# Moving the gather index conversion from the Activation engine to the Pool engine, one column at a time

A Trainium2 kernel in raw Bass, reviewed for correctness before it was run.

## The reference

~~~python
import numpy as np
import jax
import jax.numpy as jnp
def _softmax(x, axis=-1):
    return jax.nn.softmax(x, axis=axis)
def _gelu(x):
    return jax.nn.gelu(x, approximate=True)
def _silu(x):
    return jax.nn.silu(x)
def _sigmoid(x):
    return jax.nn.sigmoid(x)
def _layernorm(x, axis=-1, eps=1e-05):
    m = jnp.mean(x, axis=axis, keepdims=True)
    v = jnp.var(x, axis=axis, keepdims=True)
    return (x - m) / jnp.sqrt(v + eps)
def _scatter_add(tgt, idx, src, axis=0):
    return tgt.at[idx].add(src)
def _segment_sum(src, seg, n):
    return jax.ops.segment_sum(src, seg, n)
kernel_name = 'mk_gnn_resnorm_d2_gnn_r32_095706'
def setup_inputs(seed: int=0):
    np.random.seed(seed)
    _w = jnp.asarray
    def _rec_inputs():
        import jax
        import jax.numpy as jnp
        _gk = jax.random.key(seed)
        x = -2.644e-07 + 0.002 * jax.random.normal(jax.random.fold_in(_gk, 1), (15625, 64), jnp.float32)
        src = jax.random.randint(jax.random.fold_in(_gk, 2), (250000,), 0, 15625, jnp.int32)
        dst = jnp.minimum((15625 * jax.random.uniform(jax.random.fold_in(_gk, 3), (250000,)) ** 2.0).astype(jnp.int32), 499999)
        _o = jnp.argsort(dst, stable=True)
        src = src[_o]
        dst = dst[_o]
        edge_weight = jax.random.uniform(jax.random.fold_in(_gk, 13), (250000,), jnp.float32, 0.0, 0.999999)
        return (x, src, dst, edge_weight)
    x, src, dst, edge_weight = _rec_inputs()
    def _L0_gnn_setup():
        import jax, jax.numpy as jnp
        import numpy as np
        N_USERS = 9375
        N_ITEMS = 6250
        N = N_USERS + N_ITEMS
        E = 1250000
        DIM = 64
        N_LAYERS = 3
        key = jax.random.key(seed)
        k1, k2, k3 = jax.random.split(key, 3)
        bound = float(np.sqrt(6.0 / (N + DIM)))
        embedding = jax.random.uniform(k1, (N, DIM), dtype=jnp.float32, minval=-bound, maxval=bound)
        edge_index = jax.random.randint(k2, (2, E), 0, N, dtype=jnp.int64)
        edge_weight = jax.random.uniform(k3, (E,), dtype=jnp.float32)
        return {'embedding': embedding, 'edge_index': edge_index, 'edge_weight': edge_weight}
    _L0_gnn_all = _L0_gnn_setup()
    _L0_gnn_in = {k: v for k, v in _L0_gnn_all.items() if k in ()}
    del _L0_gnn_all
    def _L1_gnn_setup():
        import jax, jax.numpy as jnp
        import numpy as np
        N_NODES = 50000
        N_EDGES = 25000
        IN_FEATS = 64
        H_FEATS = 64
        def _sage_conv(h, src, dst, W_self, W_neigh, b, n_nodes):
            agg = jax.ops.segment_sum(h[src], dst, num_segments=n_nodes)
            deg = jax.ops.segment_sum(jnp.ones_like(dst, dtype=h.dtype), dst, num_segments=n_nodes)
            agg = agg / jnp.maximum(deg, 1.0)[:, None]
            return h @ W_self + agg @ W_neigh + b
        key = jax.random.key(seed)
        ks = jax.random.split(key, 8)
        x = jax.random.normal(ks[0], (N_NODES, IN_FEATS), dtype=jnp.float32)
        src = jax.random.randint(ks[1], (N_EDGES,), 0, N_NODES, dtype=jnp.int64)
        dst = jax.random.randint(ks[2], (N_EDGES,), 0, N_NODES, dtype=jnp.int64)
        s1 = 1.0 / np.sqrt(IN_FEATS)
        s2 = 1.0 / np.sqrt(H_FEATS)
        W_self1 = jax.random.normal(ks[3], (IN_FEATS, H_FEATS), dtype=jnp.float32) * s1
        W_neigh1 = jax.random.normal(ks[4], (IN_FEATS, H_FEATS), dtype=jnp.float32) * s1
        b1 = jnp.zeros((H_FEATS,), dtype=jnp.float32)
        W_self2 = jax.random.normal(ks[5], (H_FEATS, H_FEATS), dtype=jnp.float32) * s2
        W_neigh2 = jax.random.normal(ks[6], (H_FEATS, H_FEATS), dtype=jnp.float32) * s2
        b2 = jnp.zeros((H_FEATS,), dtype=jnp.float32)
        return {'x': x, 'src': src, 'dst': dst, 'W_self1': W_self1, 'W_neigh1': W_neigh1, 'b1': b1, 'W_self2': W_self2, 'W_neigh2': W_neigh2, 'b2': b2}
    _L1_gnn_all = _L1_gnn_setup()
    _L1_gnn_in = {k: v for k, v in _L1_gnn_all.items() if k in ('W_self1', 'W_neigh1', 'b1', 'W_self2', 'W_neigh2', 'b2')}
    del _L1_gnn_all
    return {'x': x, 'src': src, 'dst': dst, 'edge_weight': edge_weight, 'L1_gnn_W_self1': _L1_gnn_in['W_self1'], 'L1_gnn_W_neigh1': _L1_gnn_in['W_neigh1'], 'L1_gnn_b1': _L1_gnn_in['b1'], 'L1_gnn_W_self2': _L1_gnn_in['W_self2'], 'L1_gnn_W_neigh2': _L1_gnn_in['W_neigh2'], 'L1_gnn_b2': _L1_gnn_in['b2']}
def reference(x, src, dst, edge_weight, L1_gnn_W_self1, L1_gnn_W_neigh1, L1_gnn_b1, L1_gnn_W_self2, L1_gnn_W_neigh2, L1_gnn_b2):
    import jax
    import jax.numpy as jnp
    def _L0_gnn_ref(embedding, edge_index, edge_weight):
        import jax, jax.numpy as jnp
        import numpy as np
        N_USERS = 9375
        N_ITEMS = 6250
        N = N_USERS + N_ITEMS
        E = 1250000
        DIM = 64
        N_LAYERS = 3
        row, col = (edge_index[0], edge_index[1])
        x = embedding
        acc = embedding
        for _ in range(N_LAYERS):
            msgs = edge_weight[:, None] * x[row]
            x = jax.ops.segment_sum(msgs, col, num_segments=N)
            acc = acc + x
        return acc / jnp.float32(N_LAYERS + 1)
    def _L1_gnn_ref(x, src, dst, W_self1, W_neigh1, b1, W_self2, W_neigh2, b2):
        import jax, jax.numpy as jnp
        import numpy as np
        N_NODES = 50000
        N_EDGES = 25000
        IN_FEATS = 64
        H_FEATS = 64
        def _sage_conv(h, src, dst, W_self, W_neigh, b, n_nodes):
            agg = jax.ops.segment_sum(h[src], dst, num_segments=n_nodes)
            deg = jax.ops.segment_sum(jnp.ones_like(dst, dtype=h.dtype), dst, num_segments=n_nodes)
            agg = agg / jnp.maximum(deg, 1.0)[:, None]
            return h @ W_self + agg @ W_neigh + b
        n = x.shape[0]
        h = _sage_conv(x, src, dst, W_self1, W_neigh1, b1, n)
        h = jax.nn.relu(h)
        h = _sage_conv(h, src, dst, W_self2, W_neigh2, b2, n)
        return h
    edge_index = jnp.stack([src, dst])
    x = _layernorm(x + _L0_gnn_ref(x, edge_index, edge_weight), axis=-1)
    x = _layernorm(x + _L1_gnn_ref(x, src, dst, L1_gnn_W_self1, L1_gnn_W_neigh1, L1_gnn_b1, L1_gnn_W_self2, L1_gnn_W_neigh2, L1_gnn_b2), axis=-1)
    return x
_drawn_inputs = setup_inputs
def setup_inputs(seed=0):
    import zlib
    import numpy as np
    out = dict(_drawn_inputs(seed))
    spreads = {'L1_gnn_b1': (0.0, 0.1), 'L1_gnn_b2': (0.0, 0.1)}
    factors = {}
    for name, (base, spread) in spreads.items():
        noise = np.random.default_rng([zlib.crc32(name.encode()), seed]).standard_normal(out[name].shape)
        drawn = base * np.exp(spread * noise) if base else spread * noise
        out[name] = jnp.asarray(drawn.astype(out[name].dtype))
    for name, factor in factors.items():
        out[name] = (out[name] * factor).astype(out[name].dtype)
    return out
~~~

## The kernel before

This version passed the check below.

Parts that the change does not touch are left out, as marked.

~~~python
from contextlib import ExitStack
import numpy as np
import concourse.bass as bass
from concourse import mybir
F32 = mybir.dt.float32
I32 = mybir.dt.int32
U16 = mybir.dt.uint16
BF16 = mybir.dt.bfloat16
ALU = mybir.AluOpType
ACT = mybir.ActivationFunctionType
AX = mybir.AxisListType
P = 128
N, D, E = 15625, 64, 250000
LIGHT, SAGE = 3, 2
LAYERS = LIGHT + SAGE
EPS = 1e-5
SB = 2
BN = SB * P
NB = -(-N // BN)
G = NB * SB
WHOLE = N // P
NPAD = G * P
ROWS = -(-E // P)
FULL = E // P
LAST = E - FULL * P
CH = 16
EXTRAS, HEAD = 64, 128
ITEMS = ROWS + EXTRAS
CHUNKS = ITEMS // CH
TAIL = ITEMS - CHUNKS * CH
SETS = -(-ITEMS // P)
SLOTS = SETS * P
RING = 128
RCH = RING // CH
IDX = 4
HOTS = 8
LOOKAHEAD = 4
BANKS = 4
LOADS = 4
COUNT_P, COUNT_F = 125, E // 125
COUNTS = EXTRAS + 2
DVE_COUNTS = 40
EXTRAS_AT = 6
BUFS = 4
NOWHERE = 1 << 20
DB = 4
STEPS = G // DB
Q = 4
LEAD = 6
PART = [0, 48, 88, 112, G]
assert HEAD == P and EXTRAS == P // 2 and NB - 1 <= EXTRAS and HEAD % CH == 0
assert CHUNKS % 2 == 0 and 0 < TAIL < LOOKAHEAD and TAIL % 2 == 0 and EXTRAS_AT < RCH
assert CHUNKS == 4 * STEPS + 2 and STEPS % 2 == 1 and CHUNKS == 4 * (STEPS - 1) + LEAD
XNODES = 3
TOTAL = 2
def used(q):
    return sum(CH if c < CHUNKS else TAIL for c in range(q, CHUNKS + 1, RCH)) * 16
def build_program(nc, x, src, dst, edge_weight, w_self1, w_neigh1, b1, w_self2, w_neigh2, b2, out):
    table = [x] + [nc.dram_tensor(f"table{l}", (NPAD, D), F32, kind="Internal").ap() for l in range(1, LAYERS)]
    table_p = [None] + [t.rearrange("(p g) d -> p g d", p=P) for t in table[1:]]
    edges = nc.dram_tensor("edges", (ROWS, 3 * P), I32, kind="Internal").ap()
    edges_a = edges.rearrange("r (a e) -> r a e", a=3)
    by_block = nc.dram_tensor("by_block", (3 * E, 1), I32, kind="Internal").ap()
    by_block_a = by_block.rearrange("(a e) o -> a (e o)", a=3)
    ctx = ExitStack()
    with ctx:
        def sb(name, shape, dt=F32):
            return ctx.enter_context(nc.sbuf_tensor(name, shape, dt))
        def ps(name, shape, dt=F32):
            return ctx.enter_context(nc.psum_tensor(name, shape, dt))
        def sem(name):
            return ctx.enter_context(nc.semaphore(name))
        nodes = sb("nodes", [P, 4, G, D])
        degree = sb("degree", [P, G])
        src_t = sb("src_t", [P, SLOTS], U16)
        edge_t = sb("edge_t", [P, SLOTS, 2])
        item_regs = sb("item_regs", [1, SLOTS], U16)
        index = sb("index", [P, IDX, CH], I32)
        edge_c = sb("edge_c", [P, 2, CH, 2])
        msg = sb("msg", [P, RING, D + 1])
        hot = sb("hot", [P, HOTS, BN])
# ... lines 82 to 93 left out
        starts = sb("starts", [P, NB])
        block_of = sb("block_of", [P, SETS], I32)
        first_dst = sb("first_dst", [P, SETS])
        regs_f = sb("regs_f", [P, SETS])
        lane_i = sb("lane_i", [EXTRAS, 1], I32)
        lane_first = sb("lane_first", [EXTRAS, 1])
# ... lines 100 to 109 left out
        iota_i = turned[:, 1, 0:BN].bitcast(I32)
        regs_i = turned[0:SETS, 1, BN:BN + P // 2].bitcast(U16)
        room = nodes[:, 1, :, :].rearrange("p g d -> p (g d)")
        dst_i = room[0:COUNT_P, 0:COUNT_F].bitcast(I32)
# ... lines 114 to 120 left out
        at += 3 * P
        src_x = room[:, at:at + SLOTS // 2].bitcast(U16)
        assert at + SLOTS // 2 <= G * D
        rows = nodes[:, 0, :, :].rearrange("p g d -> p (g d)")[:, 0:3 * SLOTS].bitcast(I32).rearrange(
            "p (a k e) -> p a k e", a=3, k=SETS)
        src_rows = rows[:, 0, :, :].rearrange("p k e -> p (k e)")
        src_f, low, high = (nodes[:, XNODES, :, :].rearrange("p g d -> p (g d)")[:, n * SLOTS:(n + 1) * SLOTS] for n in range(3))
        low, high = low.bitcast(I32), high.bitcast(I32)
        dst_rel = nodes[:, TOTAL, :, :].rearrange("p g d -> p (g d)")[:, 0:SLOTS].rearrange("p (k e) -> p k e", k=SETS)
        extra_f = nodes[0:EXTRAS, TOTAL, :, :].rearrange("p g d -> p (g d)")[:, SLOTS:SLOTS + 5 * P].rearrange("p (a e) -> p a e", a=5)
        next_dst = sb("next_dst", [COUNT_P, 1], I32)
        falls = sb("falls", [P, 2])
        unsorted_i = sb("unsorted_i", [1, 1], I32)
        before = hot[:, 0, 0:P]
        reached = hot[:, 1, 0:NB + 1]
        inside = hot[:, 2, 0:NB]
# ... lines 137 to 150 left out
        dve_chain = sem("dve_chain")
        src_split, src_done, src_T, src_tab = (sem(n) for n in ("src_split", "src_done", "src_T", "src_tab"))
        falls_set, falls_sum, order_known, next_in = (sem(n) for n in ("falls_set", "falls_sum", "order_known", "next_in"))
        before_set, sort_chain, sort_count, edge_in, inside_set, ranked, placed, row_sorted, resorted = (
# ... lines 155 to 190 left out
        def each_row(eng, body):
            with eng.Fori(0, FULL) as r:
                body(r, P)
            body(FULL, LAST)
        @block.sync
        def _(sp):
            sp.dma_start(dst_i, dst.rearrange("(p f) -> p f", p=COUNT_P)).then_inc(dst_in, 16)
            sp.dma_start(next_dst[0:COUNT_P - 1, :], dst.rearrange("(p f) -> p f", p=COUNT_P)[1:COUNT_P, 0:1],
                         allow_slow_non_contiguous=True).then_inc(next_in, 16)
            def load_rows(a, list_, signal):
                head = min(HEAD, P)
                sp.dma_start(rows[:, a, 0, :], list_[0:head * P].rearrange("(p e) -> p e", e=P)).then_inc(signal, 16)
                sp.dma_start(rows[EXTRAS:P, a, 1, :], list_[HEAD * P:(HEAD + P - EXTRAS) * P].rearrange("(p e) -> p e", e=P)).then_inc(signal, 16)
                r0, r1 = 2 * P - EXTRAS, (SETS - 1) * P - EXTRAS
                sp.dma_start(rows[:, a, 2:SETS - 1, :], list_[r0 * P:r1 * P].rearrange("(k p e) -> p k e", p=P, e=P)).then_inc(signal, 16)
                sp.dma_start(rows[0:FULL - r1, a, SETS - 1, :], list_[r1 * P:FULL * P].rearrange("(r e) -> r e", e=P)).then_inc(signal, 16)
                sp.dma_start(rows[FULL - r1:FULL - r1 + 1, a, SETS - 1, 0:LAST],
                             list_[FULL * P:E].rearrange("(r e) -> r e", r=1)).then_inc(signal, 16)
            lists = (src, dst, edge_weight.bitcast(I32))
# ... lines 210 to 218 left out
            sp.dma_start(edges_a[FULL:ROWS, :, :], tail).then_inc(edges_out, 16)
            with if_unsorted(sp):
                def load(r, n):
                    for a, arr in enumerate((src, dst, edge_weight.bitcast(I32))):
                        sp.wait_ge(row_sorted, r + 1)
                        at = bass.ds(r * P, n)
                        sp.dma_start(edge_e[0:n, a:a + 1], arr[at].rearrange("(p o) -> p o", o=1)).then_inc(edge_in, 16)
                each_row(sp, load)
# ... lines 227 to 233 left out
                sp.wait_ge(resorted, 16 * 21)
            sp.wait_ge(src_T, 2 * SETS // 4)
            sp.wait_ge(pads_set, 7)
            sp.dma_start(nodes[:, XNODES, 0:WHOLE, :], x[0:WHOLE * P, :].rearrange("(g p) d -> p g d", p=P)).then_inc(x_in, 16)
# ... lines 238 to 245 left out
            for l in range(LAYERS):
                for q in range(Q):
                    if l == LIGHT - 1:
                        sp.wait_ge(normed, q + 1)
                        sp.dma_start(table_p[LIGHT][:, PART[q]:PART[q + 1], :],
                                     nodes[:, TOTAL, PART[q]:PART[q + 1], :]).then_inc(layer_in, 16)
                    if l == LIGHT:
                        sp.wait_ge(hidden_ready, PART[q + 1] // DB)
                        sp.dma_start(table_p[LIGHT + 1][:, PART[q]:PART[q + 1], :],
                                     nodes[:, XNODES, PART[q]:PART[q + 1], :]).then_inc(layer_in, 16)
                    if l == LIGHT + 1:
                        sp.wait_ge(normed, Q + q + 1)
                        g0, g1 = PART[q], min(PART[q + 1], WHOLE)
# ... lines 259 to 264 left out
        def _(pool):
            for a, fill in enumerate((0, NOWHERE, 0)):
                pool.memset(rows[0:EXTRAS, a, 1, :], 0).then_inc(pads_set, 1)
                pool.memset(rows[:, a, SETS - 1, :], fill).then_inc(pads_set, 1)
            for a, fill in enumerate((0, NOWHERE, 0)):
                pool.memset(tail[:, a, :], fill).then_inc(tail_set, 1)
            pool.memset(nodes[:, XNODES, WHOLE:G, :], 0.0).then_inc(pads_set, 1)
            pool.iota(iota_i, [[1, BN]], base=0, channel_multiplier=0).then_inc(iota_set, 1)
            pool.memset(ident[:, :], 0.0).then_inc(ident_set, 1)
            pool.wait_ge(ident_set, 1)
            pool.affine_select(out=ident[:, :], in_=ident[:, :], compare_op=ALU.not_equal, fill=1.0, base=0,
                               pattern=[[-1, P]], channel_multiplier=1).then_inc(ident_set, 1)
            pool.iota(block_i[:, :], [[BN, NB]], base=0, channel_multiplier=0).then_inc(item_set, 1)
            pool.iota(lane_i[:, :], [[1, 1]], base=1, channel_multiplier=1).then_inc(item_set, 1)
            with if_unsorted(pool):
                pool.memset(before, 0.0).then_inc(before_set, 1)
                pool.wait_ge(before_set, 1)
                pool.affine_select(out=before, in_=before, compare_op=ALU.is_ge, fill=1.0, base=0,
                                   pattern=[[-1, P]], channel_multiplier=1).then_inc(before_set, 1)
                pool.sem_inc(row_sorted, 1)
                def scatter(r, n):
                    pool.wait_ge(placed, r + 1)
                    pool.sem_inc(paced, 1)
                    for a in range(3):
                        pool.indirect_dma_start(by_block, bass.IndirectOffsetOnAxis(place_i[0:n, a:a + 1], axis=0),
                                                edge_e[0:n, a:a + 1], None).then_inc(scattered[a], 16)
                    for a in range(3):
                        pool.wait_ge(scattered[a], r * 16 + 16)
                    pool.sem_inc(row_sorted, 1)
                each_row(pool, scatter)
                pool.wait_ge(resorted, 16 * 21)
            def gather_chunk(layer, c, q, first=False, n=CH):
                pool.wait_ge(idx_ready, c + (layer * (CHUNKS + 1) + 1))
                if not first:
                    pool.wait_ge(items_done, c * CH + (layer * ITEMS + CH - RING + HOTS))
                    pool.sem_inc(paced, 1)
                for j in range(n):
                    pool.indirect_dma_start(msg[:, q * CH + j, 0:D], None, table[layer],
                                            bass.IndirectOffsetOnAxis(index[:, q % IDX, j:j + 1], axis=0)
                                            ).then_inc(landed[q], 16)
            for l in range(LAYERS):
                if l:
                    pool.wait_ge(layer_in, l * Q * 16)
                for q in range(RCH):
                    if l == 0 and q == EXTRAS_AT:
                        pool.wait_ge(edges_out, 64)
                        pool.wait_ge(extra_known, 1)
                        pool.sem_inc(paced, 1)
                        pool.indirect_dma_start(extra, None, edges, bass.IndirectOffsetOnAxis(extra_row[:, :], axis=0)).then_inc(extra_in, 16)
                    gather_chunk(l, q, q, first=True)
                with pool.Fori(1, CHUNKS // RCH) as turn:
                    for q in range(RCH):
                        gather_chunk(l, turn * RCH + q, q)
                for c in range(CHUNKS // RCH * RCH, CHUNKS):
                    gather_chunk(l, c, c % RCH)
                gather_chunk(l, CHUNKS, CHUNKS % RCH, n=TAIL)
                if l >= LIGHT:
                    half = l - LIGHT
                    if half == 0:
                        pool.wait_ge(degrees_known, 1)
                    pool.wait_ge(bank_free, (l + 1) * ITEMS + BANKS)
                    def means(n, h):
                        pool.wait_ge(mean_turned, n + (half * STEPS + 1))
                        gs = bass.ds(n * DB, DB)
                        pool.tensor_tensor(mean[:, h, :].rearrange("p (g d) -> p g d", g=DB), nodes[:, half, gs, :],
                                           rdeg[:, gs].unsqueeze(2).to_broadcast([P, DB, D]), ALU.mult).then_inc(mean_ready, 1)
                    steps(pool, means)
        @block.tensor
        def _(pe):
            pe.wait_ge(falls_set, 1)
            nc.tensor.matmul(stage[2][:, 0:2], ones[:, :], falls[:, :], start=True, stop=True).then_inc(falls_sum, 1)
            with if_unsorted(pe):
                pe.wait_ge(sort_count, 1)
                nc.tensor.matmul(stage[0][:, 0:NB + 1], ones[:, :], count[:, 0:NB + 1], start=True, stop=True).then_inc(ranked, 1)
                pe.wait_ge(before_set, 2)
                def rank_edges(r, n):
                    pe.wait_ge(inside_set, r + 1)
                    nc.tensor.matmul(stage[0][0:n, 0:NB], before[0:n, 0:n], inside[0:n, :], start=True, stop=True)
                    nc.tensor.matmul(stage[1][:, 0:NB], ones[0:n, :], inside[0:n, :], start=True, stop=True).then_inc(ranked, 1)
                each_row(pe, rank_edges)
            pe.wait_ge(ident_set, 2)
            for four in range(2 * SETS // 4):
                if four % (SETS // 4) == 0:
                    pe.wait_ge(src_done, 1 + four // (SETS // 4))
                rows_f = src_f if four < SETS // 4 else high.bitcast(F32)
                if four >= 2:
                    pe.wait_ge(src_tab, four - 1)
                for k in range(4):
                    c = (four % (SETS // 4) * 4 + k) * P
                    tr = nc.tensor.transpose(stage[four % 2][:, k * P:(k + 1) * P], rows_f[:, c:c + P], ident[:, :])
                tr.then_inc(src_T, 1)
            for two in range(SETS // 2):
                pe.wait_ge(rel_done, 1)
                if two >= BANKS:
# ... lines 359 to 363 left out
            pe.wait_ge(regs_ready, 1)
            nc.tensor.transpose(stage[2][0:SETS, 0:P], regs_f[:, :], ident[:, :]).then_inc(regs_T, 1)
            pe.wait_ge(counted, 2)
            nc.tensor.matmul(stage[0][0:1, 0:NB + 1], ones[:, 0:1], count[:, 0:NB + 1], start=True, stop=True)
            nc.tensor.matmul(stage[0][0:EXTRAS, P:P + 1], count[:, 1:EXTRAS + 1], ones[:, 0:1], start=True, stop=True).then_inc(edge_sum, 1)
            pe.wait_ge(extra_done, 1)
            for a in range(4):
                tr = nc.tensor.transpose(stage[1][:, a * EXTRAS:(a + 1) * EXTRAS],
                                         extra[:, 2 * P:3 * P].bitcast(F32) if a == 3 else extra_f[:, a, :], ident[0:EXTRAS, 0:EXTRAS])
            tr.then_inc(extra_T, 1)
            def sum_chunk(layer, width, c, q, n=CH):
                i = c * CH + layer * ITEMS
                if n == CH:
                    pe.wait_ge(landed[q], (c - q) * (16 * CH // RCH) + (layer * used(q) + 16 * CH))
                else:
                    pe.wait_ge(landed[q], layer * used(q) + used(q))
                for j in range(n):
                    if j % 2 == 0:
                        pe.wait_ge(bank_free, i + (j + 2))
                        pe.wait_ge(hot_ready, i + (j + 2))
                    for g in range(SB):
                        mm = nc.tensor.matmul(sums[j % BANKS][:, g * width:(g + 1) * width],
                                              hot[:, j % HOTS, g * P:(g + 1) * P],
                                              msg[:, q * CH + j, 0:width], start=True, stop=True)
                    mm.then_inc(items_done, 1)
            def sum_layer(layer, width):
                with pe.Fori(0, CHUNKS // RCH) as turn:
                    for q in range(RCH):
                        sum_chunk(layer, width, turn * RCH + q, q)
                for c in range(CHUNKS // RCH * RCH, CHUNKS):
                    sum_chunk(layer, width, c, c % RCH)
                sum_chunk(layer, width, CHUNKS, CHUNKS % RCH, n=TAIL)
            def turn_self(l, n):
                pe.wait_ge(own_ready, n + (l * STEPS + 1))
# ... lines 398 to 400 left out
            def product_self(l, n):
                pe.wait_ge(self_copied, n + (l * STEPS + 1))
                pe.wait_ge(self_out, n + (l * STEPS + 1))
                nc.tensor.matmul(stage[2][:, 0:DB * D], ones[0:1, :], bias[:, l, :, :].rearrange("p g d -> p (g d)"),
                                 start=True, stop=False)
                if l == 1:
                    nc.tensor.matmul(stage[2][:, 0:DB * D], ident[:, :],
                                     nodes[:, TOTAL, bass.ds(n * DB, DB), :].rearrange("p g d -> p (g d)"),
                                     start=False, stop=False)
                for two in range(DB // 2):
                    mm = nc.tensor.matmul(stage[2][:, two * P:(two + 1) * P], turned[:, 0, two * P:(two + 1) * P],
                                          weights[:, l, 0, :], start=False, stop=two == DB // 2 - 1)
                mm.then_inc(self_done, 1)
            def sage_layer(l, width):
                layer = LIGHT + l
                def step(n, q):
                    for k in range(4):
                        sum_chunk(layer, width, n * 4 + k, q + k)
                    product_self(l, n)
                turn_self(l, 0)
                with pe.Fori(0, STEPS // 2) as two:
                    step(two * 2, 0)
                    turn_self(l, two * 2 + 1)
                    step(two * 2 + 1, 4)
                    turn_self(l, two * 2 + 2)
                step(STEPS - 1, (STEPS - 1) % 2 * 4)
                for c in (CHUNKS - 2, CHUNKS - 1):
                    sum_chunk(layer, width, c, c % RCH)
                sum_chunk(layer, width, CHUNKS, CHUNKS % RCH, n=TAIL)
            def dense(l):
                def turn_over(n, h):
# ... lines 432 to 437 left out
                def product(n, h):
# ... lines 439 to 441 left out
                    for two in range(DB // 2):
                        mm = nc.tensor.matmul(sums[h][:, two * P:(two + 1) * P], turned[:, h, two * P:(two + 1) * P],
                                              weights[:, l, 1, :], start=True, stop=True)
                    mm.then_inc(dense_done, 1)
                turn_over(0, 0)
                with pe.Fori(0, STEPS // 2) as two:
                    turn_over(two * 2 + 1, 1)
                    product(two * 2, 0)
                    turn_over(two * 2 + 2, 0)
                    product(two * 2 + 1, 1)
                product(STEPS - 1, 0)
            with pe.Fori(0, LIGHT) as l:
                sum_layer(l, D)
            pe.wait_ge(par_in, 16 * 2 * (4 + DB))
            pe.wait_ge(normed, Q)
            sage_layer(0, D + 1)
            dense(0)
            pe.wait_ge(hidden_ready, STEPS)
            sage_layer(1, D)
            dense(1)
        @block.scalar
        def _(act):
            def node_row(n):
                return nodes[:, n, :, :].rearrange("p g d -> p (g d)")
            def clear(n):
                nc.scalar.activation(node_row(n), zero[:, 0:1].to_broadcast([P, G * D]), ACT.Copy).then_inc(cleared, 1)
            def src_columns(n):
                to = (src_x if n < SETS // 4 else src_t[:, :])
                c = n % (SETS // 4) * 512
                act.wait_ge(src_T, n + 1)
                nc.scalar.activation(to[:, c:c + 512], stage[n % 2][:, :], ACT.Copy).then_inc(src_tab, 1)
            def index_chunk(layer, c, q, first=False):
                if not first:
                    before = (q - IDX) % RCH
                    act.wait_ge(landed[before], (c - IDX - before) * (16 * CH // RCH) + (layer * used(before) + 16 * CH))
                nc.scalar.activation(index[:, q % IDX, :], (src_t[:, :] if layer else src_x)[:, bass.ds(c * CH, CH)],
                                     ACT.Copy).then_inc(idx_ready, 1)
            def index_chunks(layer):
                with act.Fori(1, CHUNKS // RCH) as turn:
                    for q in range(RCH):
                        index_chunk(layer, turn * RCH + q, q)
                for c in range(CHUNKS // RCH * RCH, CHUNKS + 1):
                    index_chunk(layer, c, c % RCH)
            src_columns(0)
            act.wait_ge(src_tab, 1)
            for c in range(IDX):
                index_chunk(0, c, c, first=True)
            for n in range(1, 2 * SETS // 4):
                src_columns(n)
            for two in range(SETS // 2):
                act.wait_ge(rel_T, two + 1)
                nc.scalar.activation(edge_t[:, two * 2 * P:(two + 1) * 2 * P, :].rearrange("p (k c) a -> p k a c", k=2),
                                     sums[two % BANKS][:, :].rearrange("p (k a c) -> p k a c", k=2, a=2), ACT.Copy).then_inc(tab_done, 1)
            act.wait_ge(regs_T, 1)
            nc.scalar.activation(regs_i, stage[2][0:SETS, 0:P], ACT.Copy).then_inc(regs_copied, 1)
            act.wait_ge(regs_copied, 1)
            act.dma_start(item_regs[0:1, :].rearrange("r (k p) -> r k p", k=SETS), regs_i).then_inc(regs_in, 16)
            act.wait_ge(starts_set, 2)
            for b in range(DVE_COUNTS, NB):
                c = IDX + (b - DVE_COUNTS) // 8
                if b > DVE_COUNTS and (b - DVE_COUNTS) % 8 == 0 and c - 1 < RCH:
                    index_chunk(0, c - 1, c - 1)
                if b > DVE_COUNTS:
                    act.wait_ge(signed, b - DVE_COUNTS)
                nc.scalar.activation(signs, dst_f, ACT.Sign, bias=starts[0:COUNT_P, b:b + 1], scale=-1.0,
                                     accum_out=below_act[0:COUNT_P, b:b + 1]).then_inc(signed, 1)
            for c in range(IDX + (NB - 1 - DVE_COUNTS) // 8, RCH):
                index_chunk(0, c, c)
            act.wait_ge(extra_T, 1)
            got = stage[1][:, 0:4 * EXTRAS].rearrange("p (a c) -> p a c", a=4)
            at = slice(HEAD, HEAD + EXTRAS)
            nc.scalar.activation(src_x[:, at], got[:, 0, :], ACT.Copy).then_inc(src_tab, 1)
            nc.scalar.activation(src_t[:, at], got[:, 1, :], ACT.Copy).then_inc(src_tab, 1)
            nc.scalar.activation(edge_t[:, at, :].rearrange("p c a -> p a c"), got[:, 2:4, :], ACT.Copy).then_inc(tab_done, 1)
            clear(0)
            act.wait_ge(x_in, 32)
            nc.scalar.activation(node_row(TOTAL), node_row(XNODES), ACT.Copy, scale=float(LIGHT + 2)).then_inc(total_set, 1)
            act.wait_ge(src_tab, 2 * SETS // 4 + 2)
            def norm(n, squares, scale):
                for q in range(Q):
                    gs = slice(PART[q], PART[q + 1])
                    act.wait_ge(centred, n * Q + q + 1)
                    nc.scalar.activation(nodes[:, squares, gs, :], nodes[:, TOTAL, gs, :], ACT.Square).then_inc(squared, 1)
                for q in range(Q):
                    gs = slice(PART[q], PART[q + 1])
                    act.wait_ge(var_set, n * Q + q + 1)
                    nc.scalar.activation(rstd[:, gs], rstd[:, gs], ACT.Sqrt, scale=scale).then_inc(std_set, 1)
            def take_own(l, n):
                if not isinstance(n, int) or n:
                    act.wait_ge(self_turned, n + l * STEPS)
                nc.scalar.activation(own[:, :].rearrange("p (g d) -> p g d", g=DB),
                                     nodes[:, XNODES if l else TOTAL, bass.ds(n * DB, DB), :], ACT.Copy).then_inc(own_ready, 1)
            def copy_self(l, n):
                act.wait_ge(self_turned, n + (l * STEPS + 1))
                nc.scalar.activation(turned[:, 0, 0:DB // 2 * P], stage[0][:, 0:DB // 2 * P], ACT.Copy).then_inc(self_copied, 1)
            def keep_self(l, n):
                act.wait_ge(self_done, n + (l * STEPS + 1))
                nc.scalar.activation(nodes[:, XNODES, bass.ds(n * DB, DB), :],
                                     stage[2][:, 0:DB * D].rearrange("p (g d) -> p g d", g=DB), ACT.Copy).then_inc(self_out, 1)
            def sage_chunks(l):
                layer = LIGHT + l
                take_own(l, 0)
                copy_self(l, 0)
                take_own(l, 1)
                for c in range(IDX, LEAD + 1):
                    index_chunk(layer, c, c)
                def around(n, q):
                    keep_self(l, n)
                    copy_self(l, n + 1)
                    for k in range(4):
                        index_chunk(layer, n * 4 + (LEAD + 1 + k), (q + LEAD + 1 + k) % RCH)
                with act.Fori(0, (STEPS - 3) // 2) as two:
                    around(two * 2, 0)
                    take_own(l, two * 2 + 2)
                    around(two * 2 + 1, 4)
                    take_own(l, two * 2 + 3)
                around(STEPS - 3, 0)
                take_own(l, STEPS - 1)
                around(STEPS - 2, 4)
                keep_self(l, STEPS - 1)
            def dense(l):
                def columns(n, h):
                    act.wait_ge(mean_turned, n + (l * STEPS + 3))
                    nc.scalar.activation(turned[:, h, 0:DB // 2 * P], stage[h][:, 0:DB // 2 * P], ACT.Copy).then_inc(mean_copied, 1)
                def result(n, h):
                    if l == 0:
                        act.wait_ge(dense_out, n + 3)
                        gs = bass.ds(n * DB, DB)
                        nc.scalar.activation(nodes[:, XNODES, gs, :], nodes[:, XNODES, gs, :], ACT.Relu).then_inc(hidden_ready, 1)
                columns(0, 0)
                with act.Fori(0, STEPS // 2) as two:
                    columns(two * 2 + 1, 1)
                    result(two * 2, 0)
                    columns(two * 2 + 2, 0)
                    result(two * 2 + 1, 1)
                result(STEPS - 1, 0)
            for l in range(LAYERS):
                if l:
                    for c in range(IDX):
                        act.wait_ge(landed[(CHUNKS - 2 + c) % RCH], l * used((CHUNKS - 2 + c) % RCH))
                        index_chunk(l, c, c, first=True)
                if l == LIGHT + 1:
                    act.wait_ge(layer_in, (LAYERS - 1) * Q * 16)
                if l == LIGHT:
                    act.wait_ge(normed, Q)
                if l and l < LIGHT:
                    for c in range(IDX, RCH):
                        index_chunk(l, c, c)
                if l < LIGHT:
                    index_chunks(l)
                else:
                    sage_chunks(l - LIGHT)
                if l == 0:
                    act.wait_ge(bounds_known, 1)
                    act.wait_ge(idx_ready, CHUNKS + 1)
                    clear(1)
                if l in (1, 2):
                    act.wait_ge(summed, l)
                    clear(l - 1)
                if l < LIGHT - 1:
                    for q in range(Q):
                        if q < Q - 1:
                            upto = act.value_load(done_by_i[0:1, PART[q + 1] // SB:PART[q + 1] // SB + 1], min_val=0, max_val=ITEMS)
                            act.wait_ge(bank_free, upto + (l * ITEMS + BANKS))
                        else:
                            act.wait_ge(bank_free, (l + 1) * ITEMS + BANKS)
                        act.dma_start(table_p[l + 1][:, PART[q]:PART[q + 1], :],
                                      nodes[:, l, PART[q]:PART[q + 1], :]).then_inc(layer_in, 16)
                if l == LIGHT - 1:
                    norm(0, XNODES, float((LIGHT + 1) ** 2))
                if l == LIGHT:
                    dense(0)
                if l == LIGHT + 1:
                    dense(1)
                    norm(1, 0, 1.0)
        @block.vector
        def _(dve):
            chained = [0]
            def link(ins):
                chained[0] += 1
                ins.then_inc(dve_chain, 1)
                dve.wait_ge(dve_chain, chained[0])
# ... lines 624 to 649 left out
            nc.vector.tensor_copy(unsorted_i[:, :], sum_f[0:1, 0:1]).then_inc(order_known, 1)
            with if_unsorted(dve):
                sorted_ = [0]
                def step(ins, base=None):
                    sorted_[0] += 1
                    ins.then_inc(sort_chain, 1)
                    dve.wait_ge(sort_chain, sorted_[0] if base is None else base + sorted_[0])
                with dve.Fori(1, NB) as b:
                    nc.vector.tensor_scalar(below, dst_f, starts[0:COUNT_P, bass.ds(b, 1)], None, ALU.is_lt, ALU.add,
                                            accum_out=count[0:COUNT_P, bass.ds(b, 1)]).then_inc(sort_chain, 1)
                    dve.wait_ge(sort_chain, b)
                sorted_[0] = NB - 1
# ... lines 662 to 695 left out
            link(nc.vector.tensor_scalar(first_dst[:, :], block_of[:, :], float(BN), None, ALU.mult))
            nc.vector.tensor_tensor(dst_rel, rows[:, 1, :, :], first_dst[:, :].unsqueeze(2).to_broadcast([P, SETS, P]),
                                    ALU.subtract).then_inc(rel_done, 1)
            dve.wait_ge(item_set, 2)
            link(nc.vector.tensor_scalar(regs_f[:, :], block_of[:, :], float(NB - 1), float(SB), ALU.min, ALU.mult))
            nc.vector.tensor_scalar(regs_f[0:EXTRAS, 1:2], lane_i[:, :], float(NB - 1), float(SB), ALU.min, ALU.mult).then_inc(regs_ready, 1)
            link(nc.vector.tensor_scalar(lane_first[:, :], lane_i[:, :], float(BN), None, ALU.mult))
            for b in range(1, DVE_COUNTS):
                link(nc.vector.tensor_scalar(below, dst_f, float(BN * b), None, ALU.is_lt, ALU.add,
                                             accum_out=count[0:COUNT_P, b:b + 1]))
            dve.sem_inc(counted, 1)
            dve.wait_ge(iota_set, 1)
            nc.vector.tensor_copy(iota_p[:, :], iota_i)
            dve.wait_ge(signed, NB - DVE_COUNTS)
            nc.vector.tensor_scalar(count[0:COUNT_P, DVE_COUNTS:NB], below_act[0:COUNT_P, DVE_COUNTS:NB], 0.5, COUNT_F / 2,
                                    ALU.mult, ALU.add).then_inc(counted, 1)
# ... lines 712 to 731 left out
            dve.sem_inc(extra_done, 1)
            dve.wait_ge(tab_done, SETS // 2 + 1)
            dve.wait_ge(regs_in, 16)
            dve.wait_ge(total_set, 1)
            def columns(layer, chunk, h):
                nc.vector.tensor_copy(edge_c[:, h, :, :], edge_t[:, bass.ds(chunk * CH, CH), :]).then_inc(cols_in, 1)
                dve.wait_ge(cols_in, chunk + (layer * (CHUNKS + 1) + 1))
            def one_hot(j):
                c = edge_c[:, j // CH % 2, j % CH, :]
                nc.vector.tensor_scalar(hot[:, j % HOTS, :], iota_p[:, :], c[:, 0:1], c[:, 1:2],
                                        ALU.is_equal, ALU.mult).then_inc(hot_ready, 1)
            def add_layer(layer, to, degrees):
# ... lines 744 to 749 left out
                def add(i, j, group):
# ... lines 751 to 759 left out
                    nc.vector.tensor_tensor(s, s, got[:, :, 0:D], ALU.add).then_inc(bank_free, 1)
                def body(turn, last):
                    i = turn * (2 * CH) + layer * ITEMS
                    for j in range(2 * CH):
# ... lines 764 to 783 left out
            with dve.Fori(0, LIGHT - 1) as l:
                dve.wait_ge(cleared, l + 1)
                add_layer(l, l, False)
                nc.vector.tensor_tensor(nodes[:, TOTAL, :, :], nodes[:, TOTAL, :, :],
                                        nodes[:, bass.ds(l, 1), :, :].rearrange("p l g d -> p (l g) d"), ALU.add).then_inc(summed, 1)
                dve.wait_ge(summed, l + 1)
            add_layer(LIGHT - 1, TOTAL, False)
            def totals(l, first, last):
                def total(n, h):
                    dve.wait_ge(dense_done, n + (l * STEPS + 1))
# ... lines 794 to 838 left out
ARGS = ["x", "src", "dst", "edge_weight", "L1_gnn_W_self1", "L1_gnn_W_neigh1", "L1_gnn_b1",
        "L1_gnn_W_self2", "L1_gnn_W_neigh2", "L1_gnn_b2"]
def kernel(**inputs):
# ... lines 842 to 845 left out
    for name in ARGS:
        a = np.ascontiguousarray(inputs[name])
        arrays[f"in_{name}"] = a
        args.append(nc.dram_tensor(f"in_{name}", a.shape, mybir.dt.from_np(a.dtype), kind="ExternalInput").ap())
    args.append(nc.dram_tensor("out", (N, D), F32, kind="ExternalOutput").ap())
# ... lines 851 to 854 left out
~~~

## The change

The gather offsets for each chunk of 16 edge rows are widened from the 16-bit source table to int32 by the same engine that issues the indirect DMAs, so each gather depends on a single column rather than a whole chunk. While Pool issues the gathers of chunk c, it copies the matching columns of chunk c+1 into the four-slot `index` ring. `idx_ready` now counts columns, with `COLUMNS = (CHUNKS + 1) * CH` per layer. The Activation engine drops its index loops and keeps table building, clearing, normalisation and the dense-layer copies.

~~~diff
--- before.py
+++ after.py
@@ -37,8 +37,9 @@
 LOOKAHEAD = 4
 BANKS = 4
 LOADS = 4
 COUNT_P, COUNT_F = 125, E // 125
+COLUMNS = (CHUNKS + 1) * CH
 COUNTS = EXTRAS + 2
 DVE_COUNTS = 40
 EXTRAS_AT = 6
 BUFS = 4
@@ -292,26 +293,42 @@
                         pool.wait_ge(scattered[a], r * 16 + 16)
                     pool.sem_inc(row_sorted, 1)
                 each_row(pool, scatter)
                 pool.wait_ge(resorted, 16 * 21)
+            def index_column(layer, c, q, j, n=1):
+                nc.gpsimd.tensor_copy(index[:, q % IDX, j:j + n], (src_t[:, :] if layer else src_x)[:, bass.ds(c * CH + j, n)]
+                                      ).then_inc(idx_ready, 1)
             def gather_chunk(layer, c, q, first=False, n=CH):
-                pool.wait_ge(idx_ready, c + (layer * (CHUNKS + 1) + 1))
+                pool.wait_ge(idx_ready, c * CH + (layer * COLUMNS + 1))
                 if not first:
                     pool.wait_ge(items_done, c * CH + (layer * ITEMS + CH - RING + HOTS))
                     pool.sem_inc(paced, 1)
+                if n == CH and not (first and q < IDX - 1):
+                    before = (q + 1 - IDX) % RCH
+                    pool.wait_ge(landed[before], (c + 1 - IDX - before) * (16 * CH // RCH) + (layer * used(before) + 16 * CH))
                 for j in range(n):
+                    if j > 0:
+                        pool.wait_ge(idx_ready, c * CH + (layer * COLUMNS + 1 + j))
                     pool.indirect_dma_start(msg[:, q * CH + j, 0:D], None, table[layer],
                                             bass.IndirectOffsetOnAxis(index[:, q % IDX, j:j + 1], axis=0)
                                             ).then_inc(landed[q], 16)
+                    if n == CH:
+                        index_column(layer, c + 1, q + 1, j)
             for l in range(LAYERS):
                 if l:
                     pool.wait_ge(layer_in, l * Q * 16)
+                else:
+                    pool.wait_ge(src_tab, 1)
+                for j in range(CH):
+                    index_column(l, 0, 0, j)
                 for q in range(RCH):
                     if l == 0 and q == EXTRAS_AT:
                         pool.wait_ge(edges_out, 64)
                         pool.wait_ge(extra_known, 1)
                         pool.sem_inc(paced, 1)
                         pool.indirect_dma_start(extra, None, edges, bass.IndirectOffsetOnAxis(extra_row[:, :], axis=0)).then_inc(extra_in, 16)
+                    if l == 0 and q == RCH - 1:
+                        pool.wait_ge(src_tab, 2 * SETS // 4 + 2)
                     gather_chunk(l, q, q, first=True)
                 with pool.Fori(1, CHUNKS // RCH) as turn:
                     for q in range(RCH):
                         gather_chunk(l, turn * RCH + q, q)
@@ -469,25 +486,9 @@
                 to = (src_x if n < SETS // 4 else src_t[:, :])
                 c = n % (SETS // 4) * 512
                 act.wait_ge(src_T, n + 1)
                 nc.scalar.activation(to[:, c:c + 512], stage[n % 2][:, :], ACT.Copy).then_inc(src_tab, 1)
-            def index_chunk(layer, c, q, first=False):
-                if not first:
-                    before = (q - IDX) % RCH
-                    act.wait_ge(landed[before], (c - IDX - before) * (16 * CH // RCH) + (layer * used(before) + 16 * CH))
-                nc.scalar.activation(index[:, q % IDX, :], (src_t[:, :] if layer else src_x)[:, bass.ds(c * CH, CH)],
-                                     ACT.Copy).then_inc(idx_ready, 1)
-            def index_chunks(layer):
-                with act.Fori(1, CHUNKS // RCH) as turn:
-                    for q in range(RCH):
-                        index_chunk(layer, turn * RCH + q, q)
-                for c in range(CHUNKS // RCH * RCH, CHUNKS + 1):
-                    index_chunk(layer, c, c % RCH)
-            src_columns(0)
-            act.wait_ge(src_tab, 1)
-            for c in range(IDX):
-                index_chunk(0, c, c, first=True)
-            for n in range(1, 2 * SETS // 4):
+            for n in range(2 * SETS // 4):
                 src_columns(n)
             for two in range(SETS // 2):
                 act.wait_ge(rel_T, two + 1)
                 nc.scalar.activation(edge_t[:, two * 2 * P:(two + 1) * 2 * P, :].rearrange("p (k c) a -> p k a c", k=2),
@@ -497,17 +498,12 @@
             act.wait_ge(regs_copied, 1)
             act.dma_start(item_regs[0:1, :].rearrange("r (k p) -> r k p", k=SETS), regs_i).then_inc(regs_in, 16)
             act.wait_ge(starts_set, 2)
             for b in range(DVE_COUNTS, NB):
-                c = IDX + (b - DVE_COUNTS) // 8
-                if b > DVE_COUNTS and (b - DVE_COUNTS) % 8 == 0 and c - 1 < RCH:
-                    index_chunk(0, c - 1, c - 1)
                 if b > DVE_COUNTS:
                     act.wait_ge(signed, b - DVE_COUNTS)
                 nc.scalar.activation(signs, dst_f, ACT.Sign, bias=starts[0:COUNT_P, b:b + 1], scale=-1.0,
                                      accum_out=below_act[0:COUNT_P, b:b + 1]).then_inc(signed, 1)
-            for c in range(IDX + (NB - 1 - DVE_COUNTS) // 8, RCH):
-                index_chunk(0, c, c)
             act.wait_ge(extra_T, 1)
             got = stage[1][:, 0:4 * EXTRAS].rearrange("p (a c) -> p a c", a=4)
             at = slice(HEAD, HEAD + EXTRAS)
             nc.scalar.activation(src_x[:, at], got[:, 0, :], ACT.Copy).then_inc(src_tab, 1)
@@ -538,27 +534,22 @@
                 act.wait_ge(self_done, n + (l * STEPS + 1))
                 nc.scalar.activation(nodes[:, XNODES, bass.ds(n * DB, DB), :],
                                      stage[2][:, 0:DB * D].rearrange("p (g d) -> p g d", g=DB), ACT.Copy).then_inc(self_out, 1)
             def sage_chunks(l):
-                layer = LIGHT + l
                 take_own(l, 0)
                 copy_self(l, 0)
                 take_own(l, 1)
-                for c in range(IDX, LEAD + 1):
-                    index_chunk(layer, c, c)
-                def around(n, q):
+                def around(n):
                     keep_self(l, n)
                     copy_self(l, n + 1)
-                    for k in range(4):
-                        index_chunk(layer, n * 4 + (LEAD + 1 + k), (q + LEAD + 1 + k) % RCH)
                 with act.Fori(0, (STEPS - 3) // 2) as two:
-                    around(two * 2, 0)
+                    around(two * 2)
                     take_own(l, two * 2 + 2)
-                    around(two * 2 + 1, 4)
+                    around(two * 2 + 1)
                     take_own(l, two * 2 + 3)
-                around(STEPS - 3, 0)
+                around(STEPS - 3)
                 take_own(l, STEPS - 1)
-                around(STEPS - 2, 4)
+                around(STEPS - 2)
                 keep_self(l, STEPS - 1)
             def dense(l):
                 def columns(n, h):
                     act.wait_ge(mean_turned, n + (l * STEPS + 3))
@@ -575,26 +566,17 @@
                     columns(two * 2 + 2, 0)
                     result(two * 2 + 1, 1)
                 result(STEPS - 1, 0)
             for l in range(LAYERS):
-                if l:
-                    for c in range(IDX):
-                        act.wait_ge(landed[(CHUNKS - 2 + c) % RCH], l * used((CHUNKS - 2 + c) % RCH))
-                        index_chunk(l, c, c, first=True)
                 if l == LIGHT + 1:
                     act.wait_ge(layer_in, (LAYERS - 1) * Q * 16)
                 if l == LIGHT:
                     act.wait_ge(normed, Q)
-                if l and l < LIGHT:
-                    for c in range(IDX, RCH):
-                        index_chunk(l, c, c)
-                if l < LIGHT:
-                    index_chunks(l)
-                else:
+                if l >= LIGHT:
                     sage_chunks(l - LIGHT)
                 if l == 0:
                     act.wait_ge(bounds_known, 1)
-                    act.wait_ge(idx_ready, CHUNKS + 1)
+                    act.wait_ge(idx_ready, COLUMNS)
                     clear(1)
                 if l in (1, 2):
                     act.wait_ge(summed, l)
                     clear(l - 1)
~~~

## The check

The check is the build for the chip, then a run in the instruction-level simulator with its race detector on. The run must end, and the outputs must be finite and agree with the reference within bounds. The ways it can end:

A. it passes
B. a data race: two accesses to the same memory (SBUF, PSUM or DRAM) that nothing orders, a PSUM bank conflict among them
C. a semaphore race: a wait that different increments can meet, or an increment or clear that is not ordered with a wait and can change what the wait sees
D. deadlock or hang: instructions wait on each other for ever, whether the build finds the cycle, the simulator stops, or the run times out
E. NaN or inf turns up in an output or on the way
F. wrong values: finite, but they differ from the reference by more than the check allows
G. a read of memory that was never written or still holds another tile's data, or an access out of bounds
H. the build refuses the kernel: no space, an operand or instruction that the hardware rules do not allow, or a check of the builder such as low-precision accumulation
I. the chip stops the program with an error

## The review, before the run

Sizes: ITEMS = 2018, CHUNKS = 126, TAIL = 2, CH = 16, RCH = 8, IDX = 4, COLUMNS = 2032.

**`idx_ready` counts.** Each layer makes 16 copies for chunk 0, then 16 in each of the 126 full `gather_chunk` calls. That is 2032 = COLUMNS. Column (c, j) is increment c*16 + j + 1, which is exactly what the j = 0 and j > 0 waits ask for. The tail call makes no copies. Safe.

**`index` reuse.** Chunk c+1 overwrites the slot of chunk c-3. The wait uses `before = (q + 1 - IDX) % RCH`. For c = 8t+3 it asks for `landed[0]` ≥ 256t + 256, the full count of that chunk. For q = 0 in turn t it gives before = 5 and (t-1)*256 + 256. Safe.

The calls that skip this wait (chunk 0, and `first and q < IDX - 1`) reuse slots last read by chunks 123 to 126 of the previous layer. `pool.wait_ge(layer_in, l * Q * 16)` covers them, because the last table store of a layer follows all sums, which follow all landings. Safe.

**`src_x` and `src_t`.** `src_tab` ≥ 1 gives columns 0–511, and chunks 0–7 need 0–127. Chunk 8 starts at column 128, the extras, and is copied at q = 7 behind `src_tab` ≥ 10 (8 + 2 increments). All of `src_t` is complete by then. The last column read is 2031, below SLOTS = 2048. Safe.

**Deadlock.** Pool issues the extras gather at q = 6 and waits for its effect at q = 7. The DVE, PE and ACT steps between do not depend on chunk 7. ACT's `act.wait_ge(idx_ready, COLUMNS)` needs only layer 0 to progress, and `cleared` ≥ 1 was given before it. No cycle.

**Legality and numerics.** A uint16 to int32 Pool copy on [128,1] SBUF operands is exact for node numbers below 15625. A dynamic even byte offset suits uint16. New dynamic waits now stand directly before indirect DMAs without `sem_inc(paced, 1)`. Nothing shown forbids this, so a small doubt remains.

**What the removed ACT waits were also ordering.** This place deserves the least trust. At l = 0, ACT issues four asynchronous stores:

`act.dma_start(table_p[l + 1][:, PART[q]:PART[q + 1], :], nodes[:, l, PART[q]:PART[q + 1], :]).then_inc(layer_in, 16)`

They read `nodes[:, 0]`. At l = 1, ACT runs `act.wait_ge(summed, l)` and then `clear(l - 1)`, which overwrites all of `nodes[:, 0]`.

Before the change, `index_chunk(1, 4..7)` and `index_chunks(1)` stood between the two. They waited on `landed` values that only layer-1 gathers can reach. Pool issues those gathers after `layer_in` ≥ 64, so the stores were known complete.

Now the loop goes directly from the fourth `dma_start` to the `summed` wait. `summed` is raised by DVE after adding `nodes[:, 0]` into TOTAL. DVE's last `bank_free` increment is what releases the fourth store, and nothing shown makes DVE wait for `layer_in` before it raises `summed`. ACT's own program order does not help, since issuing a DMA is not its completion. The Trainium skill's DMA page states that the completion semaphore is the ordering a kernel author has.

The first three stores can be outstanding too. ACT reaches them only after `idx_ready` = 2032 and the large `clear(1)`, and together the four stores move about 4 MB. The last may well finish during DVE's 7936-element add, but only by timing.

The same hole recurs at l = 2: `clear(1)` against the stores from `nodes[:, 1]` to table 2. ACT's only explicit `layer_in` wait is at l = LIGHT + 1, too late for both.

**Other ACT orderings.** `clear(1)` at l = 0 follows all `src_x` reads through `idx_ready`. The l = 4 overwrite of XNODES keeps its `layer_in` wait. `copy_self` and `keep_self` keep their PE handshakes. Safe.

The first failure should be the unordered read and write of `nodes[:, 0]` at the layer 0/1 boundary.

A 6%, B 84%, C 2%, D 2%, E 0.5%, F 1.5%, G 1%, H 2.5%, I 0.5%

Forecast: B.

## The result

The version failed with a data race.

~~~text
RaceCondition: Single-core race (core 0)
WRITE(nodes) without proper synchronization with prior op READ(nodes) that updates layer_in to 16, but this WRITE only waited on layer_in >= 0. The prior op is SDMA packets on HWDGE queue of Activation (qActDynamicHW) engines 0,1,2,3,4,5,6,7,8,9,10,11,12,13,14,15 (#1 on engine 0).
Prior Instruction I-18132 : ACT DMACopy wait:S[bank_free]>=R[Activation_tmp_18129] out=[dt.float32@table1_set:[[7936, 128], [1, 3072]]] in=[dt.float32@nodes_set:[[31744, 128], [1, 3072]]] queue=qActDynamicHW mode=Copy oob_is_err=True cce_op=AluOpType.bypass single_packet=False ant_dge_precooked=True  update:S[layer_in]+=16
Current Instruction I-18162 : ACT Activation wait:S[summed]>=1 out=[dt.float32@nodes_set:[[31744, 128], [1, 7936]]] in=[dt.float32@zero_set:[[1, 128], [0, 7936]], 0, 1, 0] func=ActivationFunctionType.Copy  update:S[cleared]++1
~~~

## The repair

A later version passed the same check. Against the failing version:

~~~diff
--- before.py
+++ after.py
@@ -292,28 +292,26 @@
                     for a in range(3):
                         pool.wait_ge(scattered[a], r * 16 + 16)
                     pool.sem_inc(row_sorted, 1)
                 each_row(pool, scatter)
                 pool.wait_ge(resorted, 16 * 21)
             def index_column(layer, c, q, j, n=1):
                 nc.gpsimd.tensor_copy(index[:, q % IDX, j:j + n], (src_t[:, :] if layer else src_x)[:, bass.ds(c * CH + j, n)]
                                       ).then_inc(idx_ready, 1)
             def gather_chunk(layer, c, q, first=False, n=CH):
-                pool.wait_ge(idx_ready, c * CH + (layer * COLUMNS + 1))
+                pool.wait_ge(idx_ready, c * CH + (layer * COLUMNS + CH))
                 if not first:
                     pool.wait_ge(items_done, c * CH + (layer * ITEMS + CH - RING + HOTS))
-                    pool.sem_inc(paced, 1)
+                pool.sem_inc(paced, 1)
                 if n == CH and not (first and q < IDX - 1):
                     before = (q + 1 - IDX) % RCH
                     pool.wait_ge(landed[before], (c + 1 - IDX - before) * (16 * CH // RCH) + (layer * used(before) + 16 * CH))
                 for j in range(n):
-                    if j > 0:
-                        pool.wait_ge(idx_ready, c * CH + (layer * COLUMNS + 1 + j))
                     pool.indirect_dma_start(msg[:, q * CH + j, 0:D], None, table[layer],
                                             bass.IndirectOffsetOnAxis(index[:, q % IDX, j:j + 1], axis=0)
                                             ).then_inc(landed[q], 16)
                     if n == CH:
                         index_column(layer, c + 1, q + 1, j)
             for l in range(LAYERS):
                 if l:
                     pool.wait_ge(layer_in, l * Q * 16)
                 else:
@@ -573,18 +571,19 @@
                     act.wait_ge(normed, Q)
                 if l >= LIGHT:
                     sage_chunks(l - LIGHT)
                 if l == 0:
                     act.wait_ge(bounds_known, 1)
                     act.wait_ge(idx_ready, COLUMNS)
                     clear(1)
                 if l in (1, 2):
                     act.wait_ge(summed, l)
+                    act.wait_ge(layer_in, l * Q * 16)
                     clear(l - 1)
                 if l < LIGHT - 1:
                     for q in range(Q):
                         if q < Q - 1:
                             upto = act.value_load(done_by_i[0:1, PART[q + 1] // SB:PART[q + 1] // SB + 1], min_val=0, max_val=ITEMS)
                             act.wait_ge(bank_free, upto + (l * ITEMS + BANKS))
                         else:
                             act.wait_ge(bank_free, (l + 1) * ITEMS + BANKS)
                         act.dma_start(table_p[l + 1][:, PART[q]:PART[q + 1], :],
~~~

## Which parts matter

Each of these was run through the same check:

- only the part of the repair at lines 301 to 304 (from `pool.wait_ge(idx_ready, c * CH + (layer * COLUMNS + 1))`) of the failing version: failed with a data race, as before
- only the part of the repair at lines 309 to 310 (from `if j > 0:`) of the failing version: failed with a data race ("RaceCondition: Single-core race (core 0) / READ(index) without proper synchronization with prior op WRITE(index) which is Pool instruction #22, but this READ is only synchronized with Pool instructions through #21. / Prior Instruction I-278 :  PL TensorCopy out=[dt.int32@index_set+1:[[64, 128], [1, 1]]] in=[dt.uint16@nodes_set+28641:[[63488, 128], [1, 1]]]  update:S[idx_ready]++1")
- only the part of the repair at lines 582 to 582 (from `clear(l - 1)`) of the failing version: passed the check

## Why

**The fault.** ACT ends layer 0 by issuing four asynchronous stores:

`act.dma_start(table_p[l + 1][:, PART[q]:PART[q + 1], :], nodes[:, l, PART[q]:PART[q + 1], :]).then_inc(layer_in, 16)`

With l = 0 they read `nodes[:, 0]`. In the failing version, the next ACT work is the l = 1 trip: `act.wait_ge(summed, l)` and then `clear(l - 1)`, which writes zeros over all of `nodes[:, 0]`. No wait on `layer_in` stands between the stores and the clear.

The tool's two instructions fit this. The prior read covers 3072 elements per partition, which is 48 × 64, the first part of `PART = [0, 48, 88, 112, G]`. It brings `layer_in` to 16. The write covers 7936 = 124 × 64 elements from the start of `nodes`, with `wait:S[summed]>=1`. The checker finds that it "only waited on layer_in >= 0". The `summed` increment shows that DVE has read `nodes[:, 0]`. It does not show that the DMA engines have.

**What ordered it before.** The removed l = 1 calls `index_chunk(l, c, c)` for c = 4 to 7 waited on `landed[0]` to `landed[3]` at `used(before)` + 256. Only layer-1 gathers can reach that value. Pool issues them behind `pool.wait_ge(layer_in, l * Q * 16)`, which is 64, all four stores. ACT therefore reached the clear only after the stores were complete. Moving the index copies to Pool took this indirect ordering away.

**What repairs it.** The single added line `act.wait_ge(layer_in, l * Q * 16)` before `clear(l - 1)` passed the check alone. At l = 1 it waits for 4 × 16 = 64. At l = 2 it waits for 128, the eight stores of layers 0 and 1. It is a cure, since it waits for completion of the very DMAs that read the buffer. It cannot wait on itself, because the awaited stores come earlier in ACT's own order.

**What has nothing to do with it.** The chunk-wide wait (`+ CH`) with the unconditional `pool.sem_inc(paced, 1)` failed with the same data race when applied alone.

Removing the `j > 0` waits alone gave a different race, on `index`. The remaining wait at `+ 1` covers only the first column of a chunk. The tool names the write to `index_set+1`, the second column of slot 0, as unsynchronized. Those deleted waits were thus needed as long as the first wait stayed at `+ 1`. The two parts together trade per-column waits for one wait per chunk and make the `paced` increment unconditional. That pair without the `layer_in` wait was not run.

**Not settled.** The tool printed one report. Whether the l = 2 clear of `nodes[:, 1]` would also have been flagged was not run. It has the same shape in the code, and the added line covers it. Nothing printed says whether any value actually came out wrong in the simulator.

## On a chip

It could do harm on a chip: a store still reading `nodes[:, 0]` when ACT clears it would put zeros into `table1`, and the layer-1 gathers would then fetch wrong rows, with nothing in the code shown to detect it. The Trainium skill's DMA page names the completion semaphore, at its full count, as the ordering a kernel author has, and neither ACT's program order nor `summed` supplies that here. How often the stores would lose the race is a matter of timing that nothing shown measures.

## The review in hindsight

The review was right, on letter and on place. The deciding step was to ask what the deleted `index_chunk` waits ordered besides the `index` ring. It followed `landed` back through Pool to `layer_in` ≥ 64, and then found that `summed` carries no such ordering.

One small point of emphasis differs. The review put the fourth store first and added that "The first three stores can be outstanding too". The tool's report names the first store, the one that brings `layer_in` to 16. No part of the argument depended on which store was named.

Its doubt about the missing `sem_inc(paced, 1)` was left open with a small chance. The run of the `layer_in` line alone passed without that change, so the doubt is closed for this check.

## What to carry to other kernels

When work moves off an engine, list every wait that leaves with it and ask what else in that engine's program came after those waits, not only the buffer they were written for. Here waits on `landed` also carried the completion of stores from another buffer. Before overwriting a DMA's source, look for a wait on that DMA's own completion semaphore, at a count that other DMAs on the semaphore cannot supply without it, or a chain that leads back to such a wait. A semaphore from another reader of the same buffer does not by itself show that the DMA has finished.
